# A change to a kernel

A Trainium2 kernel in Tile for eight cores. Each change is traced through the code before it is run; then its result is given, and at the end why.

## The inputs

From the reference program:

~~~python
kernel_name = 'mk_macaron_d1_jaxref_r4_713f3a'
~~~

The reference program's inputs, by name, type and shape, before any split over the cores:

~~~text
L0_attn_x: bfloat16 [8, 512, 256]
L0_attn_Wqkv: bfloat16 [4, 768, 256]
L0_attn_bqkv: bfloat16 [4, 768]
L0_attn_Wo: bfloat16 [4, 256, 256]
L0_attn_bo: bfloat16 [4, 256]
L0_ffn_Wc: bfloat16 [256, 32, 4]
L0_ffn_bc: bfloat16 [32, 4]
L0_ffn_W1: bfloat16 [32, 4, 256, 32]
L0_ffn_b1: bfloat16 [32, 4, 32]
L0_ffn_W2: bfloat16 [32, 4, 256, 32]
L0_ffn_b2: bfloat16 [32, 4, 256]
~~~

## The kernel

This version passes the check below.

~~~python
from contextlib import ExitStack
from concourse import mybir
from concourse.masks import make_identity
from concourse.libnrt import PhysicalAddress, logical_to_physical_core_id
from concourse.replica_groups import get_dma_mask_from_physical
CH = ("core_a", "core_b", "hbm")
BF = mybir.dt.bfloat16
F32 = mybir.dt.float32
ALU = mybir.AluOpType
ACTF = mybir.ActivationFunctionType
AX = mybir.AxisListType
ENG = mybir.EngineType
def input_shard_spec():
    return {
        "L0_attn_x": (CH, None, None),
        "L0_ffn_W1": (CH, None, None, None),
        "L0_ffn_W2": (CH, None, None, None),
        "L0_attn_Wqkv": (("core_a", "core_b"), "hbm", None),
        "L0_attn_Wo": (("core_a", "core_b"), "hbm", None),
    }
def kernel(tc, ins, outs):
    nc = tc.nc
    x = ins["L0_attn_x"]
    out = outs[0]
    with (
        tc.sbuf_pool(name="per", bufs=1) as per,
        tc.sbuf_pool(name="wk", bufs=2) as wk,
        tc.psum_pool(name="ps", bufs=1) as ps,
    ):
        turn = {"A": 0, "B": 0}
        ring = {"A": ("S", "T"), "B": ("Q", "C", "K", "C")}
        nbuf = {"S": 2, "T": 2, "C": 2, "Q": 1, "K": 1}
        def bank(tag, dt=F32, shape=None):
            shape = shape or ([128, 512] if dt == F32 else [128, 1024])
            if tag in turn:
                r = ring[tag]
                t = r[turn[tag] % len(r)]
                turn[tag] += 1
                tag = t
            return ps.tile(shape, dt, name="bk" + tag, tag=tag, bufs=nbuf[tag])
        pid = nc.sync.partition_id()
        w1s = per.tile([128, 16, 64], BF, name="w1s")
        xb = per.tile([128, 4, 256], BF, name="xb")
        wc = per.tile([128, 2, 128], BF, name="wc")
        w2s = per.tile([128, 4, 8, 32], BF, name="w2s")
        tieL = per.tile([128, 128], BF, name="tieL")
        was = per.tile([128, 4, 256], BF, name="was")
        b1 = per.tile([128, 128], BF, name="b1")
        b2 = per.tile([128, 256], BF, name="b2")
        bqkv = per.tile([128, 768], BF, name="bqkv")
        bo = per.tile([128, 256], BF, name="bo")
        nc.vector.memset(tieL[:], 0.0)
        nc.vector.memset(tieL[0:3, :], 1.0)
        nc.vector.memset(bqkv[:], 0.0)
        with tc.manual_schedule(engines={ENG.SP, ENG.Activation}):
            nc.sync.dma_start(out=w1s[:], in_=ins["L0_ffn_W1"][:, :, :, :].rearrange("e s (p h) f -> p (e s) (h f)", h=2))
            nc.scalar.dma_start(out=xb[:], in_=x[0].rearrange("(k p) d -> p k d", p=128))
            nc.sync.dma_start(out=wc[:], in_=ins["L0_ffn_Wc"][:, :, :].rearrange("(h p) e s -> p h (e s)", p=128))
            nc.scalar.dma_start(out=w2s[:].rearrange("p e q f -> p e (q f)"), in_=ins["L0_ffn_W2"][:, :, :, :].rearrange("e s (p q) f -> (s p) e (q f)", q=8))
            nc.sync.dma_start(out=tieL[0:1, :], in_=ins["L0_ffn_bc"][:, :].rearrange("e s -> (e s)").unsqueeze(0))
            nc.sync.dma_start(out=bqkv[0:4, :], in_=ins["L0_attn_bqkv"][:, :])
            nc.sync.dma_start(out=b1[:], in_=ins["L0_ffn_b1"][:, :, :].rearrange("e s f -> e (s f)").unsqueeze(0).to_broadcast([4, 32, 128]))
            nc.sync.dma_start(out=b2[:], in_=ins["L0_ffn_b2"][:, :, :].rearrange("e s d -> (e s) d"))
        order = tc.manual_schedule(engines={ENG.PE, ENG.DVE, ENG.Activation, ENG.Pool})
        order.__enter__()
        W1 = per.tile([128, 8, 1024], BF, name="W1")
        W2 = [per.tile([128, 8, 512], BF, name=f"W2{h}") for h in range(2)]
        WQ = per.tile([128, 8, 768], BF, name="WQ")
        WO = per.tile([128, 8, 256], BF, name="WO")
        ident = per.tile([128, 128], BF, name="ident")
        warm = per.tile([1, 1], F32, name="warm")
        nc.vector.memset(warm[:], 0.0)
        nc.scalar.activation(warm[:], warm[:], ACTF.Exp)
        mhalf = per.tile([128, 2], F32, name="mhalf")
        nc.vector.memset(mhalf[:], -0.5)
        tieF = per.tile([3, 32], F32, name="tieF")
        tieV = per.tile([3, 32], F32, name="tieV")
        tieH = per.tile([3, 32], BF, name="tieH")
        tieR = per.tile([128, 32], BF, name="tieR")
        masks = per.tile([128, 2], F32, name="masks")
        auxm = per.tile([128, 2], F32, name="auxm")
        ablk = [per.tile([128, 32, 4, 8], BF, name=f"ablk{a}") for a in range(2)]
        dmask = per.tile([128, 32], BF, name="dmask")
        bvD = per.tile([128, 2, 4, 128], BF, name="bvD")
        b2p = per.tile([128, 256], BF, name="b2p")
        bop = per.tile([128, 256], F32, name="bop")
        x1r = per.tile([128, 4, 256], F32, name="x1r")
        mpads = [per.tile([128, 2, 272], BF, name=f"mpad{j}") for j in range(4)]
        vps = [per.tile([128, 16, 17], BF, name=f"vp{j}") for j in range(4)]
        x1 = per.tile([128, 4, 256], F32, name="x1")
        x2 = per.tile([128, 4, 256], F32, name="x2")
        x1h = per.tile([128, 4, 256], BF, name="x1h")
        x1l = per.tile([128, 4, 256], BF, name="x1l")
        bof = per.tile([128, 256], F32, name="bof")
        ident2 = per.tile([128, 128], BF, name="ident2")
        xaT = per.tile([128, 2, 4, 128], BF, name="xaT")
        oTs = [per.tile([128, 2, 128], BF, name=f"oT{i}") for i in range(3)]
        oTp = per.tile([128, 2, 128, 4], BF, name="oTp")
        yTs = per.tile([128, 2, 128, 4], BF, name="yTs")
        ym = [per.tile([128, 256], BF, name=f"ym{j}") for j in range(4)]
        ys = [per.tile([128, 8, 256], BF, name=f"ys{j}") for j in range(4)]
        lns = {}
        def ln_t(v, k):
            st = wk.tile([128, 6], F32, name="st", tag="st", bufs=4)
            nc.vector.bn_stats(st[:], v)
            lns["t", k] = st
        def ln_pair(k, eps=1e-5):
            mv = wk.tile([128, 2, 2], F32, name="mvp", tag="mvp", bufs=2)
            for j in range(2):
                nc.vector.bn_aggr(mv[:, j], lns["t", k + j][:])
            ve = wk.tile([128, 2], F32, name="vep", tag="vep", bufs=2)
            nc.vector.tensor_scalar(ve[:], mv[:, :, 1], eps, None, ALU.add)
            rs = wk.tile([128, 2], F32, name="rsp", tag="rsp", bufs=2)
            nc.gpsimd.tensor_tensor(rs[:], ve[:], mhalf[:], ALU.pow)
            for j in range(2):
                lns["m", k + j], lns["r", k + j] = mv[:, j], rs[:, j:j + 1]
        def ln_a(v, o, k):
            nm = wk.tile([128, 1], F32, name="nm", tag="nm", bufs=4)
            nc.vector.scalar_tensor_tensor(nm[:], lns["m", k][:, 0:1], -1.0, lns["r", k], ALU.mult, ALU.mult)
            nc.scalar.activation(o, v, ACTF.Identity, bias=nm[:], scale=lns["r", k])
        def ln_p(v, o, k):
            nc.vector.tensor_scalar(o, v, lns["m", k][:, 0:1], lns["r", k], ALU.subtract, ALU.mult)
        def transposed(xn, k):
            pt = bank("S", BF, [128, 2, 128])
            for h in range(2):
                nc.tensor.transpose(pt[:, h, :], xn[:, k, h * 128:(h + 1) * 128], ident[:])
            return pt
        xn1 = wk.tile([128, 4, 256], BF, name="xn", tag="xn")
        make_identity(nc, ident[:])
        nc.gpsimd.iota(tieF[:], pattern=[[1, 32]], base=0, channel_multiplier=0, allow_small_or_imprecise_dtypes=True)
        nc.vector.memset(dmask[:], 0.0)
        for s in range(4):
            nc.vector.memset(dmask[32 * s:32 * s + 32, 8 * s:8 * s + 8], 1.0)
        nc.vector.tensor_scalar(ident2[:], ident[:], 2.0, None, ALU.mult)
        nc.vector.tensor_scalar(tieV[:], tieF[:], 1e-6 / 31.0, None, ALU.mult)
        nc.vector.tensor_copy(tieH[:], tieV[:])
        nc.vector.memset(tieR[:], 0.0)
        nc.vector.tensor_sub(tieR[0:3, :], tieV[:], tieH[:])
        nc.vector.tensor_copy(tieR[0:2, :], tieH[0:2, :])
        nc.vector.memset(tieR[0:1, :], 1.0)
        idv = ident[:].rearrange("p (r q c) -> p q r c", r=4, q=2)
        for q in range(2):
            nc.vector.tensor_reduce(masks[:, q:q + 1], idv[:, q], AX.XY, ALU.add)
            nc.vector.tensor_reduce(auxm[:, q:q + 1], idv[:, 1 - q, :, 0:1], AX.XY, ALU.add)
        for a in range(2):
            nc.gpsimd.memset(ablk[a][:, 16:32], 0.0)
        w1m = per.tile([128, 4, 2, 4, 32], BF, name="w1m")
        nc.vector.tensor_copy(w1m[:].rearrange("p e h s f -> p e s h f"),
                              w1s[:].rearrange("p (e s) (h f) -> p e s h f", s=4, h=2))
        W1v = W1[:].rearrange("p r (e h q) -> p (r e) h q", e=4, h=2)
        WQv = WQ[:].rearrange("p r (c h q) -> p r c h q", c=3, h=2)
        WOv = WO[:].rearrange("p r (h q) -> p r h q", h=2)
        stack = ExitStack()
        cc = stack.enter_context(tc.collective(replica_groups=[list(range(8))],
                                               shared_outs=[W1[:], W2[0][:], W2[1][:], WQ[:], WO[:]], sems=5))
        def send(j, dst, src):
            inc = cc.remote_dma_broadcast_einops(dst[:], src, remote_sem=cc.sems[j], repeat="R p f -> S p R f")
            return lambda: cc.wait_inc(cc.sems[j], inc, acquire=[dst[:]])
        arrive = send(0, W1, w1m[:].rearrange("p a b c d -> p (a b c d)"))
        arrive()
        w2m = [per.tile([128, 4, 128], BF, name=f"w2m{h}") for h in range(2)]
        def flip_w2(h):
            nc.vector.transpose(out=w2m[h][:], in_=w2s[:, :, 4 * h:4 * h + 4, :].rearrange("p e q f -> p e (q f)"))
        ln_t(xb[:, 0, :], 0)
        ln_t(xb[:, 1, :], 1)
        ln_pair(0)
        ln_t(xb[:, 2, :], 2)
        ln_t(xb[:, 3, :], 3)
        ln_p(xb[:, 0, :], xn1[:, 0, :], 0)
        ln_pair(2)
        ln_p(xb[:, 1, :], xn1[:, 1, :], 1)
        flip_w2(0)
        ln_p(xb[:, 2, :], xn1[:, 2, :], 2)
        ln_p(xb[:, 3, :], xn1[:, 3, :], 3)
        flip_w2(1)
        def send_w2():
            waits = [send(1 + h, W2[h], w2m[h][:].rearrange("p a b -> p (a b)")) for h in range(2)]
            for w in waits:
                w()
            late = [(was[:, 0:3, :], ins["L0_attn_Wqkv"][0].rearrange("(c p) d -> p c d", p=128), was[0:1, 0, 0:1]),
                    (was[:, 3, :], ins["L0_attn_Wo"][0], was[0:1, 3, 0:1]),
                    (bo[:], ins["L0_attn_bo"][:, :].unsqueeze(0).to_broadcast([32, 4, 256]), bo[0:1, 0:1])]
            for d, i, t in late:
                nc.gpsimd.memset(t, 0.0)
            for d, i, t in late:
                nc.sync.dma_start(out=d, in_=i)
            nc.gpsimd.memset(bvD[:], 0.0)
            nc.gpsimd.tensor_copy(b2p[:].rearrange("p (c b) -> p b c", c=8), b2[:].rearrange("p (b c) -> p b c", c=8))
            for j in range(4):
                nc.gpsimd.memset(mpads[j][:], 0.0)
                nc.gpsimd.memset(vps[j][:], 1.0)
            nc.gpsimd.memset(oTp[:], 0.0)
            nc.gpsimd.memset(yTs[:], 0.0)
        def bias_constants():
            pb = bank("A", BF, [128, 2, 4])
            for j in range(2):
                nc.tensor.transpose(pb[:, j, :], bqkv[0:4, (4 + j) * 128:(5 + j) * 128], ident[0:4, 0:4])
            for i in range(4):
                nc.vector.tensor_copy(bvD[:, :, i, i::4], pb[:, 0:2, i:i + 1].to_broadcast([128, 2, 32]))
        def send_wa():
            nc.gpsimd.tensor_scalar(bo[:], bo[:], 0.25, 0.0, ALU.mult, ALU.add)
            pt = bank("A", BF)
            for c in range(4):
                for h in range(2):
                    nc.tensor.transpose(pt[:, (c * 2 + h) * 128:(c * 2 + h + 1) * 128],
                                        was[:, c, h * 128:(h + 1) * 128], ident[:])
            waits = []
            quarter = lambda o, i: nc.scalar.activation(o, i, ACTF.Identity, scale=0.25)
            for j, dst, a, b, copy in ((3, WQ, 0, 768, nc.vector.tensor_copy), (4, WO, 768, 1024, quarter)):
                wam = per.tile([128, b - a], BF, name=f"wam{j}")
                copy(wam[:], pt[:, a:b])
                waits.append(send(j, dst, wam[:]))
            for w in waits:
                w()
            stack.close()
        def fill(tag, n, cold=False):
            b = bank(tag)
            for _ in range(n):
                nc.tensor.matmul(b[:], ident[:], (bqkv[:, 0:512] if cold else W1[:, 0, 0:512]), start=True, stop=True)
        def ffn(src, dst, xn, pre=None, post=None):
            permT = wk.tile([128, 512], BF, name="permT", tag="permT")
            perm = wk.tile([128, 4, 128], BF, name="perm", tag="perm")
            G = [wk.tile([128, 2, 128, 8], BF, name="G", tag="G", bufs=2) for _ in range(2)]
            wb, gb, xnT, ib = {}, {}, {}, {}
            def turn(k):
                wb[k] = bank("C" if pre and k > 1 else "AB"[k // 2])
                pt = wb[k][:, 0:128].bitcast(BF)
                for h in range(2):
                    nc.tensor.transpose(pt[:, h * 128:(h + 1) * 128], xn[:, k, h * 128:(h + 1) * 128], ident[:])
                nc.tensor.matmul(wb[k][:, 128:256].rearrange("p (n t) -> p n t", t=32), tieL[:],
                                 tieR[:].unsqueeze(1).to_broadcast([128, 4, 32]), start=True, stop=False)
                xnT[k] = wk.tile([128, 2, 128], BF, name="xnT", tag="xnT", bufs=4)
                nc.scalar.copy(xnT[k][:].rearrange("p h t -> p (h t)"), pt)
            def logits(k):
                lg = wb[k][:, 128:256].rearrange("p (n t) -> p n t", t=32)
                for h in range(2):
                    nc.tensor.matmul(lg, wc[:, h, :], xnT[k][:, h, :], start=False, stop=(h == 1))
            def pick(*ks):
                mx = {k: wk.tile([128, 4], F32, name="mx", tag="mx", bufs=4) for k in ks}
                lg = {k: wb[k][:, 128:256].rearrange("p (n t) -> p n t", t=32) for k in ks}
                for k in ks:
                    nc.vector.tensor_reduce(mx[k][:], lg[k], AX.X, ALU.max)
                for k in ks:
                    nc.vector.tensor_tensor(permT[:, 128 * k:128 * k + 128].rearrange("p (n t) -> p n t", t=32), lg[k],
                                            mx[k][:].unsqueeze(2).to_broadcast([128, 4, 32]), ALU.is_equal)
            def choose(k):
                pp = wb[k][:, 256:320].bitcast(BF)
                nc.tensor.transpose(pp, permT[:, k * 128:(k + 1) * 128], ident[:])
                nc.scalar.copy(perm[:, k, :], pp)
            def gather_start(a, fills=0):
                if a not in gb:
                    gb[a] = [bank("AB"[a], shape=[128, 2, 2, 128]) for _ in range(4)]
                for _ in range(fills):
                    nc.tensor.matmul(gb[a][0][:].rearrange("p a b c -> p (a b c)"), ident[:], W1[:, 0, 0:512], start=True, stop=True)
            def gather(a):
                gather_start(a)
                for i in range(2):
                    k = 2 * a + i
                    for h in range(2):
                        for j in range(4):
                            nc.tensor.matmul(gb[a][j][:, i, h, :], xn[32 * j:32 * j + 32, k, h::2],
                                             perm[32 * j:32 * j + 32, k, :], start=True, stop=True)
            def spread(a, js=range(4)):
                for j in js:
                    o = G[a][:, :, :, j::4].rearrange("p h e k -> p k h e")
                    if j % 2:
                        nc.scalar.copy(o, gb[a][j][:])
                    else:
                        nc.vector.tensor_copy(o, gb[a][j][:])
            def bias(a):
                ib[a] = [bank("AB"[a]) for _ in range(2)]
                for eb in range(2):
                    p = 64 * a + 32 * eb
                    r = slice(p, p + 32)
                    nc.tensor.matmul(ib[a][eb][:], b1[r], ident[r, p + 16 * eb:p + 16 * eb + 16].unsqueeze(2).to_broadcast([32, 16, 32]),
                                     start=True, stop=False)
            def inner(a, eb):
                for e16 in range(16):
                    e = eb * 16 + e16
                    for h in range(2):
                        nc.tensor.matmul(ib[a][eb][:, e16 * 32:(e16 + 1) * 32], W1v[:, e, h, :],
                                         G[a][:, h, 4 * e:4 * e + 4, :].rearrange("p s n -> p (s n)"),
                                         start=False, stop=(h == 1 and e16 == 15))
                if eb:
                    iv = ib[a][eb][:].rearrange("p (e s n) -> p e s n", e=16, s=4)
                    for s in range(4):
                        nc.scalar.activation(ablk[a][32 * s:32 * s + 32, 16:32, s, :],
                                             iv[32 * s:32 * s + 32, :, s, :], ACTF.Relu)
                else:
                    nc.vector.scalar_tensor_tensor(ablk[a][:, 0:16].rearrange("p e s n -> p e (s n)"),
                                                   ib[a][eb][:].rearrange("p (e q) -> p e q", e=16), 0.0,
                                                   dmask[:].unsqueeze(1).to_broadcast([128, 16, 32]), ALU.max, ALU.mult)
            rpT, rp, sb = {}, {}, {}
            def outer(a, eb, hs=(0, 1), split=False, flip=False):
                jobs = []
                for h in hs:
                    if eb == 0:
                        rpT[a, h] = wk.tile([128, 8, 128], BF, name=f"rpT{h}", tag=f"rpT{h}", bufs=2)
                    rb = bank("AB"[a])
                    for e16 in range(16):
                        e = eb * 16 + e16
                        nc.tensor.matmul(rb[:, e16 * 32:(e16 + 1) * 32], W2[h][:, e // 4, (e % 4) * 128:(e % 4) * 128 + 128],
                                         ablk[a][:, e].rearrange("p s n -> p (s n)"), start=True, stop=True)
                    o = rpT[a, h][:, :, eb * 64:eb * 64 + 64].rearrange("p n e -> p e n")
                    i = rb[:].rearrange("p (e n) -> p e n", n=8)
                    scalar = (eb == 1) != flip if len(hs) == 1 else h
                    jobs.append((nc.scalar.copy if scalar else nc.vector.tensor_copy, o, i))
                for n in ((slice(0, 4), slice(4, 8)) if split else (slice(0, 8),)):
                    for f, o, i in jobs:
                        f(o[:, :, n], i[:, :, n])
            def back(k, hs=(0, 1)):
                a = k // 2
                if k not in rp:
                    rp[k] = wk.tile([128, 4, 256], BF, name="rp", tag="rp", bufs=4)
                for h in hs:
                    tb = bank("AB"[a], BF, [128, 512])
                    for j in range(4):
                        nc.tensor.transpose(tb[:, j * 128:(j + 1) * 128], rpT[a, h][:, 4 * (k % 2) + j, :], ident[:])
                    scalar = k % 2 if len(hs) == 1 else h
                    cp = nc.scalar.copy if scalar else nc.vector.tensor_copy
                    cp(rp[k][:, :, 128 * h:128 * h + 128], tb[:].rearrange("p (j c) -> p j c", j=4))
            def scatter(k):
                sb[k] = bank("AB"[k // 2] if pre else "TQCC"[k], shape=[128, 256])
                if not pre:
                    nc.tensor.matmul(sb[k][:].rearrange("p (c b) -> p c b", c=8), ident2[:], src[:, k, :].rearrange("p (b c) -> p c b", c=8),
                                     start=True, stop=False)
                nc.tensor.matmul(sb[k][:], permT[:, 128 * k:128 * k + 128], b2p[:], start=bool(pre), stop=False)
                for j in range(4):
                    n = 4 * k + j
                    nc.tensor.matmul(sb[k][32 * j:32 * j + 32, :], permT[:, 32 * n:32 * n + 32], rp[k][:, j, :],
                                     start=False, stop=True)
            def add(k):
                nc.vector.scalar_tensor_tensor(dst(k).rearrange("p (b c) -> p b c", c=8), sb[k][:].rearrange("p (c b) -> p b c", c=8), 0.5,
                                               src[:, k, :].rearrange("p (b c) -> p b c", c=8), ALU.mult, ALU.add)
            if pre:
                us, keep, refill = pre
                for k in range(2):
                    ln_t(us[k], k)
                keep(0)
                ln_pair(0)
                for k in range(2, 4):
                    ln_t(us[k], k)
                keep(1)
                ln_pair(2)
                for k in range(2):
                    ln_p(src[:, k, :], xn[:, k, :], k)
                    turn(k)
                for k in range(2, 4):
                    ln_p(src[:, k, :], xn[:, k, :], k)
                logits(0)
                logits(1)
                pick(0, 1)
                turn(2)
                turn(3)
                refill(1)
                choose(0)
                logits(2)
                choose(1)
                logits(3)
                pick(2, 3)
                gather(0)
                gather_start(1, 1)
                choose(2)
                choose(3)
                spread(0)
                gather_start(1, 1)
                gather(1)
                bias(0)
                spread(1)
                inner(0, 0)
                inner(0, 1)
                bias(1)
                outer(0, 0)
                outer(0, 1)
                inner(1, 0)
                back(0)
                inner(1, 1)
                scatter(0)
                add(0)
                outer(1, 0)
                back(1)
                outer(1, 1, split=True)
                scatter(1)
                add(1)
                for k in (2, 3):
                    back(k)
                for k in (2, 3):
                    scatter(k)
                    add(k)
                return
            turn(0)
            turn(1)
            fill("K", 2, True)
            logits(0)
            logits(1)
            pick(0, 1)
            turn(2)
            turn(3)
            fill("K", 2, True)
            choose(0)
            choose(1)
            logits(2)
            logits(3)
            pick(2, 3)
            send_w2()
            gather(0)
            choose(2)
            choose(3)
            spread(0)
            gather(1)
            bias(0)
            spread(1)
            inner(0, 0)
            bias(1)
            inner(0, 1)
            inner(1, 0)
            inner(1, 1)
            bias_constants()
            for a in range(2):
                for eb in range(2):
                    outer(a, eb, (0,))
            for eb in range(2):
                outer(0, eb, (1,), flip=True)
            for k in range(2):
                back(k, (0,))
            send_wa()
            for eb in range(2):
                outer(1, eb, (1,), flip=True)
            for k in range(2):
                back(k, (1,))
            for k in range(2, 4):
                back(k, (0,))
            scatter(0)
            for k in range(2, 4):
                back(k, (1,))
            scatter(1)
            post(0, sb)
            for k in range(2, 4):
                scatter(k)
            post(2, sb)
        xna = wk.tile([128, 4, 256], BF, name="xn", tag="xn")
        def natural(v):
            return v.rearrange("p (b c) -> p b c", c=8)
        def keep1(k, sb):
            nc.scalar.activation(natural(x1[:, k, :]), sb[k][:].rearrange("p (c b) -> p b c", c=8), ACTF.Identity, scale=0.5)
        late = []
        def before_attention(k0, sb):
            for k in (k0, k0 + 1):
                ln_t(sb[k][:], k)
            ln_pair(k0, 4e-5)
            if k0 == 0:
                keep1(0, sb)
                keep1(1, sb)
                return
            fill("K", 4)
            def turn_a(m, copy):
                pt = transposed(xna, m)
                copy(xaT[:, :, :, 32 * m:32 * m + 32].rearrange("p h i m -> p h m i"),
                     pt[:].rearrange("p h (m i) -> p h m i", i=4))
                if m == 0:
                    fill("K", 1)
            def norm_a(k, f):
                f(sb[k][:].rearrange("p (c b) -> p b c", c=8), natural(xna[:, k, :]), k)
            norm_a(1, ln_a)
            norm_a(0, ln_p)
            turn_a(0, nc.scalar.copy)
            norm_a(3, ln_a)
            norm_a(2, ln_p)
            turn_a(1, nc.vector.tensor_copy)
            turn_a(2, nc.vector.tensor_copy)
            turn_a(3, nc.scalar.copy)
            late.extend(lambda k=k: keep1(k, sb) for k in (2, 3))
        ffn(xb, None, xn1, post=before_attention)
        def split(k):
            v = slice(k, k + 2)
            nc.gpsimd.tensor_copy(x1h[:, v], x1[:, v])
            nc.gpsimd.tensor_tensor(x1r[:, v], x1[:, v], x1h[:, v], ALU.subtract)
        split(0)
        qkb, vbs, q0s, kxs, q2s, pTs, obs, s1, s2, mts, os_, kps = ({} for _ in range(12))
        def kq(i):
            if i:
                b = bank("Q", shape=[128, 4, 128])
                qk = [b[:, g, :] for g in range(4)]
            else:
                b = [bank("T", shape=[128, 2, 128]) for _ in range(2)]
                qk = [b[g // 2][:, g % 2, :] for g in range(4)]
            for g in range(4):
                if g < 2:
                    nc.tensor.matmul(qk[g], bqkv[:, g * 128:(g + 1) * 128], ident[:, i:i + 1].to_broadcast([128, 128]),
                                     start=True, stop=False)
                for h in range(2):
                    nc.tensor.matmul(qk[g], WQv[:, 2 * i + g // 3, g % 3, h, :], xaT[:, h, i, :],
                                     start=(g >= 2 and h == 0), stop=(h == 1))
            qkb[i] = b
        def kq_out(i):
            qk = qkb[i]
            q0 = wk.tile([128, 2, 2, 128], BF, name="q0", tag="q0", bufs=4)
            kx = wk.tile([128, 2, 2, 128], BF, name="kx", tag="kx", bufs=4)
            q0s[i], kxs[i] = q0, kx
            if i == 0:
                kp = wk.tile([128, 2, 128], BF, name="kp", tag="kp", bufs=1)
                nc.scalar.copy(kp[:], qk[1][:])
                kps[0] = kp[:]
                for u in range(2):
                    nc.gpsimd.tensor_scalar(kx[:, u], kps[0], masks[:, u:u + 1], auxm[:, u:u + 1], ALU.mult, ALU.add)
                    nc.vector.tensor_scalar(q0[:, u], qk[0][:], masks[:, u:u + 1], None, ALU.mult)
                return
            c = wk.tile([128, 4, 128], BF, name="qkc", tag="qkc", bufs=4)
            nc.scalar.copy(c[:], qk[:])
            kps[i] = c[:, 2:4]
            for u in range(2):
                if i == 1:
                    nc.vector.tensor_scalar(q0[:, u], c[:, 0:2], masks[:, u:u + 1], None, ALU.mult)
                else:
                    nc.gpsimd.tensor_scalar(q0[:, u], c[:, 0:2], masks[:, u:u + 1], 0.0, ALU.mult, ALU.add)
                nc.gpsimd.tensor_scalar(kx[:, u], c[:, 2:4], masks[:, u:u + 1], auxm[:, u:u + 1], ALU.mult, ALU.add)
        def val(i, fills=0):
            b = bank("K")
            vbs[i] = b[:, 0:256]
            for _ in range(fills):
                nc.tensor.matmul(b[:], ident[:], W1[:, 0, 0:512], start=True, stop=True)
            for h in range(2):
                nc.tensor.matmul(vbs[i].rearrange("p (c e) -> p c e", c=2), xaT[:, h, i, :], WQv[:, 2 * i + 1, 1:3, h, :],
                                 start=(h == 0), stop=(h == 1))
        def bias_row(cs):
            if 0 in cs:
                vbs["b"] = bank("K", shape=[128, 256])
            b = vbs["b"]
            for c in cs:
                for h in range(2):
                    nc.tensor.matmul(b[:].rearrange("p (c e) -> p c e", c=2), bvD[:, h, c, :], WOv[:, 2 * c:2 * c + 2, h, :],
                                     start=(c == 0 and h == 0), stop=(c == 3 and h == 1))
            if 3 in cs:
                nc.scalar.copy(bof[:], b[:])
        def val_out(i):
            nc.scalar.copy(vps[i][:, :, 0:16], vbs[i].rearrange("p (h e) -> p h e", e=16))
        def scores(f, w, g, v, tag="T", mid=None):
            one, two = [], []
            if 0 <= f < 4:
                s1[f, w] = [bank("S") for _ in range(2)]
                one = [(s1[f, w][r], 2 * w + r, q0s[f], kps[f].unsqueeze(1).to_broadcast([128, 2, 2, 128])) for r in range(2)]
            if 0 <= g < 4:
                s2[g, v] = [bank(tag) for _ in range(2)]
                two = [(s2[g, v][r], 2 * v + r, kxs[g], q2s[g]) for r in range(2)]
            for n, jobs in enumerate(list(zip(one, two)) if one and two else [[j] for j in one] if mid else [one + two]):
                if n and mid:
                    mid()
                for b in range(2):
                    for u in range(2):
                        sl = (b * 2 + u) * 128
                        for sb, r, lhs, rhs in jobs:
                            p = slice(32 * r, 32 * r + 32)
                            nc.tensor.matmul(sb[:, sl:sl + 128], lhs[p, u, b, :], rhs[p, u, b, :], start=True, stop=True)
        def first_out(i, w, r2):
            r = 2 * w + r2
            nc.vector.tensor_reduce(mpads[i][:, :, 32 * r + 16:32 * r + 16 + 129:128].rearrange("p u b -> p b u"),
                                    s1[i, w][r2][:].rearrange("p (b u k) -> p b u k", b=2, u=2), AX.X, ALU.max, negate=True)
        def shift_start(i, fills=0):
            b = bank("C")
            for _ in range(fills):
                nc.tensor.matmul(b[:], ident[:], W1[:, 0, 0:512], start=True, stop=True)
            mts[i] = b[:, 0:256].bitcast(BF)
        def shift(i):
            if i not in mts:
                shift_start(i)
            for u in range(2):
                for b in range(2):
                    nc.tensor.transpose(mts[i][:, (u * 2 + b) * 128:(u * 2 + b + 1) * 128],
                                        mpads[i][:, u, 16 * u + b * 128:16 * u + b * 128 + 128], ident[:])
        def shift_out(i):
            q2 = wk.tile([128, 2, 2, 128], BF, name="q2", tag="q2")
            nc.vector.tensor_tensor(q2[:].rearrange("p u b t -> p (u b t)"), mts[i], q0s[i][:].rearrange("p u b t -> p (u b t)"), ALU.add)
            q2s[i] = q2
        def second_out(i, w):
            for r2 in range(2):
                pT = wk.tile([128, 512], BF, name="pT", tag="pT", bufs=16)
                nc.scalar.activation(pT[:], s2[i, w][r2][:], ACTF.Exp, scale=0.25)
                pTs[i, 2 * w + r2] = pT
        def weigh_start(i, tag="C", fills=0):
            b = bank(tag)
            for _ in range(fills):
                nc.tensor.matmul(b[:], ident[:], W1[:, 0, 0:512], start=True, stop=True)
            obs[i] = b[:, 0:272].rearrange("p (h e) -> p h e", e=17)
        def weigh(i, w, tag="C"):
            if i not in obs or (i == 3 and w):
                weigh_start(i, tag)
            for r in (2 * w, 2 * w + 1):
                for b in range(2):
                    for u in range(2):
                        sl = (b * 2 + u) * 128
                        hd = 8 * b + 2 * r + u
                        nc.tensor.matmul(obs[i][:, hd, :], pTs[i, r][:, sl:sl + 128], vps[i][:, hd, :], start=True, stop=True)
        def weigh_out(i):
            ob = obs[i]
            rc = wk.tile([128, 16], F32, name="rc", tag="rc")
            nc.vector.reciprocal(rc[:], ob[:, :, 16])
            o = wk.tile([128, 16, 16], BF, name="o", tag="o")
            nc.vector.tensor_tensor(o[:], ob[:, :, 0:16], rc[:].unsqueeze(2).to_broadcast([128, 16, 16]), ALU.mult)
            os_[i] = o
        def weigh_half(w):
            ob = obs[3].rearrange("p (b w x) e -> p b w x e", b=2, w=2)[:, :, w]
            rc = wk.tile([128, 2, 4], F32, name="rch", tag="rch")
            nc.vector.reciprocal(rc[:], ob[:, :, :, 16])
            if w == 0:
                os_[3] = wk.tile([128, 16, 16], BF, name="o", tag="o")
            nc.vector.tensor_tensor(os_[3][:].rearrange("p (b w x) e -> p b w x e", b=2, w=2)[:, :, w], ob[:, :, :, 0:16],
                                    rc[:].unsqueeze(3).to_broadcast([128, 2, 4, 16]), ALU.mult)
        def turn_o(i, tag="C"):
            ot = bank(tag, BF, [128, 2, 128])
            for h in range(2):
                nc.tensor.transpose(ot[:, h, :], os_[i][:, 8 * h:8 * h + 8, :].rearrange("p a b -> p (a b)"), ident[:])
            nc.scalar.copy(oTp[:, :, :, 3] if i == 3 else oTs[i][:], ot[:])
        ubs = []
        ubanks = []
        def project_start(t):
            b = bank(t, shape=[128, 2, 256])
            ubs.extend(b[:, j, :] for j in range(2))
            ubanks.append(b)
        def warm_up(n):
            for _ in range(n):
                nc.tensor.matmul(ubanks[-1][:].rearrange("p a b -> p (a b)"), ident[:], W1[:, 0, 0:512], start=True, stop=True)
        def project_more(u, parts):
            b = ubanks[u]
            for p in parts:
                nc.tensor.matmul(b[:], ident[:], (x1h, x1l)[p][:, 2 * u:2 * u + 2], start=(p == 0), stop=False)
        def project(i, tag, copy, fills=0):
            b = bank(tag)
            for _ in range(fills):
                nc.tensor.matmul(b[:], ident[:], W1[:, 0, 0:512], start=True, stop=True)
            z = b[:, 0:256].rearrange("p (c m) -> p c m", c=2)
            for c in range(2):
                for h in range(2):
                    nc.tensor.matmul(z[:, c, :], WOv[:, 2 * i + c, h, :], oTs[i][:, h, :], start=(h == 0), stop=(h == 1))
            copy(yTs[:, :, :, i], z)
        def unpermute(ks):
            for k in ks:
                for c in range(2):
                    nc.tensor.matmul(ubs[k][:, 128 * c:128 * c + 128],
                                     yTs[:, c, 32 * k:32 * k + 32, :].rearrange("p a b -> p (a b)"), ident[:],
                                     start=False, stop=(c == 1 and k % 2 == 1))
        def project_last(ks):
            for k in ks:
                for h in range(2):
                    nc.tensor.matmul(ubs[k].rearrange("p (c e) -> p c e", c=2),
                                     oTp[:, h, 32 * k:32 * k + 32, :].rearrange("p a b -> p (a b)"),
                                     WOv[:, 6:8, h, :], start=False, stop=False)
        def at(f, i, *a):
            if 0 <= i < 4:
                f(i, *a)
        kq(0)
        kq_out(0)
        for f in late:
            f()
        kq(1)
        scores(0, 0, 9, 1)
        first_out(0, 0, 0)
        first_out(0, 0, 1)
        kq_out(1)
        val(0)
        val_out(0)
        bias_row((0, 1))
        scores(0, 1, 9, 0)
        kq(2)
        first_out(0, 1, 0)
        first_out(0, 1, 1)
        kq_out(2)
        for f in range(1, 4):
            scores(f, 0, f - 2, 1)
            first_out(f, 0, 0)
            shift(f - 1)
            shift_out(f - 1)
            first_out(f, 0, 1)
            at(second_out, f - 2, 1)
            if f == 1:
                kq(3)
                split(2)
            if f == 2:
                val(1)
                val_out(1)
                project_start("Q")
            if f == 3:
                val(3)
                val_out(3)
            scores(f, 1, f - 1, 0, mid=(lambda: project_more(0, (f - 2,))) if f > 1 else None)
            if f == 2:
                val(2)
            first_out(f, 1, 0)
            first_out(f, 1, 1)
            second_out(f - 1, 0)
            if f == 1:
                kq_out(3)
                bias_row((2, 3))
                nc.gpsimd.tensor_tensor(bop[:], bof[:], bo[:], ALU.add)
                for k in range(4):
                    nc.gpsimd.tensor_tensor(x1l[:, k], x1r[:, k], bop[:], ALU.add)
            if f == 2:
                val_out(2)
        for w in range(2):
            weigh(0, w, "K")
        shift_start(3, 1)
        scores(9, 0, 2, 1)
        second_out(2, 1)
        shift(3)
        weigh_out(0)
        shift_out(3)
        weigh_start(1, "C", 2)
        scores(9, 0, 3, 0, "S")
        second_out(3, 0)
        weigh(1, 0)
        weigh(1, 1)
        weigh_out(1)
        scores(9, 0, 3, 1)
        second_out(3, 1)
        weigh(2, 0)
        weigh(2, 1)
        weigh_out(2)
        turn_o(0)
        turn_o(1, "S")
        weigh(3, 0, "S")
        weigh_half(0)
        project_start("K")
        project_more(1, (0,))
        weigh(3, 1, "T")
        weigh_half(1)
        turn_o(2)
        project(0, "S", nc.vector.tensor_copy)
        project(1, "T", nc.scalar.copy)
        turn_o(3)
        project(2, "C", nc.vector.tensor_copy)
        project_more(1, (1,))
        project_last((0, 1))
        unpermute((0, 1))
        project_last((2, 3))
        unpermute((2, 3))
        idle = bank("S")
        def refill(n):
            for _ in range(n):
                nc.tensor.matmul(idle[:], ident[:], W1[:, 0, 0:512], start=True, stop=True)
        refill(6)
        def keep(j):
            nc.scalar.activation(x2[:, 2 * j:2 * j + 2], ubanks[j][:], ACTF.Identity)
        ov = out[:, :, :].rearrange("r (k p) d -> p r k d", p=128)
        with tc.collective(replica_groups=[list(range(8))], shared_outs=[t[:] for t in ys], sems=4) as cc:
            xn2 = wk.tile([128, 4, 256], BF, name="xn", tag="xn")
            ffn(x2, lambda k: ym[k][:], xn2, pre=(ubs, keep, refill))
            order.__exit__(None, None, None)
            cc.wait_entry_barrier(synchronizes=[t[:] for t in ys])
            for j in range(4):
                for arm in tc.SwitchCoreId([ENG.Pool], n=128):
                    rank = arm.logical % 8
                    phys = [logical_to_physical_core_id(arm.logical - rank + r, arm.node_id_4) for r in range(8)]
                    mask = [get_dma_mask_from_physical(p, phys[0]) for p in phys]
                    if rank:
                        pa = PhysicalAddress.from_phys(phys[0])
                        cc.remote_dma(ys[j][:, rank, :], ym[j][:], remote_sem=cc.sems[j], pid=pa.pnc, routing_id=pa.rid,
                                      dma_engine_mask=mask[rank])
                    else:
                        cc.wait_inc(cc.sems[j], sum(m.bit_count() for m in mask[1:]), acquire=[ys[j][:]])
            with tc.If(pid == 0):
                for j in range(4):
                    nc.sync.dma_start(out=ov[:, 0, j, :], in_=ym[j][:])
                    nc.sync.dma_start(out=ov[:, 1:8, j, :], in_=ys[j][:, 1:8, :])
~~~

## The check

Each version is built for the chip and then run in the instruction-level simulator with its race detector on. The run must end, and the outputs must be finite and agree with the reference within bounds. A version can fail by a data race, a semaphore race, a deadlock, NaN or inf, wrong values, a read of memory that it has not written, or a refusal by the build. The simulator fills memory that was never written with NaN and refuses most reads of bytes that still belong to an earlier tile. Tile gives a tile its slot at its first write; tiles of one tag take their slots in the order in which the code first writes them, while other ready work may be reordered; a deadlock over slots is found when the kernel is built. The race detector takes semaphore waits and drains, with what follows from them, as order. Queue order serves between TensorE's matmuls and transposes, except in the row-tile case below; on another engine it does not order a compute instruction's write after an earlier compute instruction's read, whatever the distance. It also counts as data races, when nothing orders them, two engines on one PSUM bank and 32-partition quadrant, reads included; two matmuls from different row tiles of one tiling mode into one bank and quadrant; and two Pool instructions in which different Q7 cores both read or both write the same 16 partitions, the cores being counted from each operand's start partition. A wait on an engine's compute instruction covers its earlier compute instructions. Most reads of SBUF or PSUM bytes last written under another tensor's name are refused, padding included.

## Change 1, to the kernel above

~~~diff
--- before.py
+++ after.py
@@ -79,8 +79,8 @@
         tieR = per.tile([128, 32], BF, name="tieR")
         masks = per.tile([128, 2], F32, name="masks")
         auxm = per.tile([128, 2], F32, name="auxm")
-        ablk = [per.tile([128, 32, 4, 8], BF, name=f"ablk{a}") for a in range(2)]
-        dmask = per.tile([128, 32], BF, name="dmask")
+        ablk = per.tile([128, 32, 4, 16], BF, name="ablk")
+        dmask = per.tile([128, 64], BF, name="dmask")
         bvD = per.tile([128, 2, 4, 128], BF, name="bvD")
         b2p = per.tile([128, 256], BF, name="b2p")
         bop = per.tile([128, 256], F32, name="bop")
@@ -130,7 +130,7 @@
         nc.gpsimd.iota(tieF[:], pattern=[[1, 32]], base=0, channel_multiplier=0, allow_small_or_imprecise_dtypes=True)
         nc.vector.memset(dmask[:], 0.0)
         for s in range(4):
-            nc.vector.memset(dmask[32 * s:32 * s + 32, 8 * s:8 * s + 8], 1.0)
+            nc.vector.memset(dmask[32 * s:32 * s + 32, 16 * s:16 * s + 16], 1.0)
         nc.vector.tensor_scalar(ident2[:], ident[:], 2.0, None, ALU.mult)
         nc.vector.tensor_scalar(tieV[:], tieF[:], 1e-6 / 31.0, None, ALU.mult)
         nc.vector.tensor_copy(tieH[:], tieV[:])
@@ -142,8 +142,8 @@
         for q in range(2):
             nc.vector.tensor_reduce(masks[:, q:q + 1], idv[:, q], AX.XY, ALU.add)
             nc.vector.tensor_reduce(auxm[:, q:q + 1], idv[:, 1 - q, :, 0:1], AX.XY, ALU.add)
-        for a in range(2):
-            nc.gpsimd.memset(ablk[a][:, 16:32], 0.0)
+        for b in (1, 3):
+            nc.gpsimd.memset(ablk[:, 8 * b:8 * b + 8], 0.0)
         w1m = per.tile([128, 4, 2, 4, 32], BF, name="w1m")
         nc.vector.tensor_copy(w1m[:].rearrange("p e h s f -> p e s h f"),
                               w1s[:].rearrange("p (e s) (h f) -> p e s h f", s=4, h=2))
@@ -220,7 +220,7 @@
         def ffn(src, dst, xn, pre=None, post=None):
             permT = wk.tile([128, 512], BF, name="permT", tag="permT")
             perm = wk.tile([128, 4, 128], BF, name="perm", tag="perm")
-            G = [wk.tile([128, 2, 128, 8], BF, name="G", tag="G", bufs=2) for _ in range(2)]
+            G = wk.tile([128, 2, 128, 16], BF, name="G", tag="G", bufs=1)
             wb, gb, xnT, ib = {}, {}, {}, {}
             def turn(k):
                 wb[k] = bank("C" if pre and k > 1 else "AB"[k // 2])
@@ -262,65 +262,61 @@
                                              perm[32 * j:32 * j + 32, k, :], start=True, stop=True)
             def spread(a, js=range(4)):
                 for j in js:
-                    o = G[a][:, :, :, j::4].rearrange("p h e k -> p k h e")
+                    o = G[:, :, :, 8 * a + j:8 * a + 8:4].rearrange("p h e k -> p k h e")
                     if j % 2:
                         nc.scalar.copy(o, gb[a][j][:])
                     else:
                         nc.vector.tensor_copy(o, gb[a][j][:])
-            def bias(a):
-                ib[a] = [bank("AB"[a]) for _ in range(2)]
-                for eb in range(2):
-                    p = 64 * a + 32 * eb
-                    r = slice(p, p + 32)
-                    nc.tensor.matmul(ib[a][eb][:], b1[r], ident[r, p + 16 * eb:p + 16 * eb + 16].unsqueeze(2).to_broadcast([32, 16, 32]),
+            def bias():
+                for b in range(4):
+                    ib[b] = bank("A")
+                    r = slice(32 * b, 32 * b + 32)
+                    nc.tensor.matmul(ib[b][:], b1[r], ident[r, 40 * b:40 * b + 8].unsqueeze(2).to_broadcast([32, 8, 64]),
                                      start=True, stop=False)
-            def inner(a, eb):
-                for e16 in range(16):
-                    e = eb * 16 + e16
+            def inner(b):
+                for e8 in range(8):
+                    e = 8 * b + e8
                     for h in range(2):
-                        nc.tensor.matmul(ib[a][eb][:, e16 * 32:(e16 + 1) * 32], W1v[:, e, h, :],
-                                         G[a][:, h, 4 * e:4 * e + 4, :].rearrange("p s n -> p (s n)"),
-                                         start=False, stop=(h == 1 and e16 == 15))
-                if eb:
-                    iv = ib[a][eb][:].rearrange("p (e s n) -> p e s n", e=16, s=4)
+                        nc.tensor.matmul(ib[b][:, e8 * 64:(e8 + 1) * 64], W1v[:, e, h, :],
+                                         G[:, h, 4 * e:4 * e + 4, :].rearrange("p s n -> p (s n)"),
+                                         start=False, stop=(h == 1 and e8 == 7))
+                if b % 2:
+                    iv = ib[b][:].rearrange("p (e s n) -> p e s n", e=8, s=4)
                     for s in range(4):
-                        nc.scalar.activation(ablk[a][32 * s:32 * s + 32, 16:32, s, :],
+                        nc.scalar.activation(ablk[32 * s:32 * s + 32, 8 * b:8 * b + 8, s, :],
                                              iv[32 * s:32 * s + 32, :, s, :], ACTF.Relu)
                 else:
-                    nc.vector.scalar_tensor_tensor(ablk[a][:, 0:16].rearrange("p e s n -> p e (s n)"),
-                                                   ib[a][eb][:].rearrange("p (e q) -> p e q", e=16), 0.0,
-                                                   dmask[:].unsqueeze(1).to_broadcast([128, 16, 32]), ALU.max, ALU.mult)
-            rpT, rp, sb = {}, {}, {}
-            def outer(a, eb, hs=(0, 1), split=False, flip=False):
-                jobs = []
-                for h in hs:
-                    if eb == 0:
-                        rpT[a, h] = wk.tile([128, 8, 128], BF, name=f"rpT{h}", tag=f"rpT{h}", bufs=2)
-                    rb = bank("AB"[a])
-                    for e16 in range(16):
-                        e = eb * 16 + e16
-                        nc.tensor.matmul(rb[:, e16 * 32:(e16 + 1) * 32], W2[h][:, e // 4, (e % 4) * 128:(e % 4) * 128 + 128],
-                                         ablk[a][:, e].rearrange("p s n -> p (s n)"), start=True, stop=True)
-                    o = rpT[a, h][:, :, eb * 64:eb * 64 + 64].rearrange("p n e -> p e n")
-                    i = rb[:].rearrange("p (e n) -> p e n", n=8)
-                    scalar = (eb == 1) != flip if len(hs) == 1 else h
-                    jobs.append((nc.scalar.copy if scalar else nc.vector.tensor_copy, o, i))
-                for n in ((slice(0, 4), slice(4, 8)) if split else (slice(0, 8),)):
-                    for f, o, i in jobs:
-                        f(o[:, :, n], i[:, :, n])
-            def back(k, hs=(0, 1)):
-                a = k // 2
+                    nc.vector.scalar_tensor_tensor(ablk[:, 8 * b:8 * b + 8].rearrange("p e s n -> p e (s n)"),
+                                                   ib[b][:].rearrange("p (e q) -> p e q", e=8), 0.0,
+                                                   dmask[:].unsqueeze(1).to_broadcast([128, 8, 64]), ALU.max, ALU.mult)
+            rpT = [wk.tile([128, 16, 128], BF, name=f"rpT{h}", tag=f"rpT{h}", bufs=1) for h in range(2)]
+            rp, sb = {}, {}
+            def outer(b, h, scalar, halves=False):
+                rb = bank("A" if b > 1 else "B")
+                for e8 in range(8):
+                    e = 8 * b + e8
+                    nc.tensor.matmul(rb[:, e8 * 64:(e8 + 1) * 64], W2[h][:, e // 4, (e % 4) * 128:(e % 4) * 128 + 128],
+                                     ablk[:, e].rearrange("p s n -> p (s n)"), start=True, stop=True)
+                f = nc.scalar.copy if scalar else nc.vector.tensor_copy
+                o = rpT[h][:, :, 32 * b:32 * b + 32].rearrange("p n e -> p e n")
+                i = rb[:].rearrange("p (e n) -> p e n", n=16)
+                if not halves:
+                    f(o, i)
+                    return
+                f(o[:, :, 0:8], i[:, :, 0:8])
+                return lambda: f(o[:, :, 8:16], i[:, :, 8:16])
+            def back(k, hs=(0, 1), tag=None):
                 if k not in rp:
                     rp[k] = wk.tile([128, 4, 256], BF, name="rp", tag="rp", bufs=4)
                 for h in hs:
-                    tb = bank("AB"[a], BF, [128, 512])
+                    tb = bank(tag or "AB"[k // 2], BF, [128, 512])
                     for j in range(4):
-                        nc.tensor.transpose(tb[:, j * 128:(j + 1) * 128], rpT[a, h][:, 4 * (k % 2) + j, :], ident[:])
+                        nc.tensor.transpose(tb[:, j * 128:(j + 1) * 128], rpT[h][:, 4 * k + j, :], ident[:])
                     scalar = k % 2 if len(hs) == 1 else h
                     cp = nc.scalar.copy if scalar else nc.vector.tensor_copy
                     cp(rp[k][:, :, 128 * h:128 * h + 128], tb[:].rearrange("p (j c) -> p j c", j=4))
             def scatter(k):
-                sb[k] = bank("AB"[k // 2] if pre else "TQCC"[k], shape=[128, 256])
+                sb[k] = bank("BBAA"[k] if pre else "TQCC"[k], shape=[128, 256])
                 if not pre:
                     nc.tensor.matmul(sb[k][:].rearrange("p (c b) -> p c b", c=8), ident2[:], src[:, k, :].rearrange("p (b c) -> p c b", c=8),
                                      start=True, stop=False)
@@ -365,26 +361,28 @@
                 spread(0)
                 gather_start(1, 1)
                 gather(1)
-                bias(0)
                 spread(1)
-                inner(0, 0)
-                inner(0, 1)
-                bias(1)
-                outer(0, 0)
-                outer(0, 1)
-                inner(1, 0)
-                back(0)
-                inner(1, 1)
+                bias()
+                for b in range(4):
+                    inner(b)
+                rest = []
+                for b in range(4):
+                    for h in range(2):
+                        rest.append(outer(b, h, h, b > 0))
+                back(0, tag="B")
+                for f in rest[2:4]:
+                    f()
                 scatter(0)
                 add(0)
-                outer(1, 0)
-                back(1)
-                outer(1, 1, split=True)
+                for f in rest[4:6]:
+                    f()
+                back(1, tag="B")
+                for f in rest[6:8]:
+                    f()
                 scatter(1)
                 add(1)
                 for k in (2, 3):
                     back(k)
-                for k in (2, 3):
                     scatter(k)
                     add(k)
                 return
@@ -408,28 +406,20 @@
             choose(3)
             spread(0)
             gather(1)
-            bias(0)
             spread(1)
-            inner(0, 0)
-            bias(1)
-            inner(0, 1)
-            inner(1, 0)
-            inner(1, 1)
+            bias()
+            for b in range(4):
+                inner(b)
             bias_constants()
-            for a in range(2):
-                for eb in range(2):
-                    outer(a, eb, (0,))
-            for eb in range(2):
-                outer(0, eb, (1,), flip=True)
-            for k in range(2):
+            for b in range(4):
+                outer(b, 0, b % 2)
+            for k in range(4):
                 back(k, (0,))
             send_wa()
-            for eb in range(2):
-                outer(1, eb, (1,), flip=True)
+            for b in range(4):
+                outer(b, 1, 1 - b % 2)
             for k in range(2):
                 back(k, (1,))
-            for k in range(2, 4):
-                back(k, (0,))
             scatter(0)
             for k in range(2, 4):
                 back(k, (1,))
~~~

### Trace

1. The diff, in order.
- `ablk`: two [128,32,4,8] tiles become one [128,32,4,16]. `dmask` grows from 32 to 64 columns, with ones at `16*s:16*s+16`.
- Pool memsets now cover `ablk[:, 8*b:8*b+8]` for b = 1, 3.
- `G`: two tiles at bufs=2 become one [128,2,128,16] at bufs=1. `spread` indexes `8*a + j:8*a + 8:4`.
- `bias()` takes four "A" banks. `inner(b)` runs 8 experts of 64 columns.
- `rpT`: two [128,16,128] tiles at bufs=1. `outer(b, h, scalar, halves)` uses "A" for b>1, else "B", and may return a deferred second-half copy.
- `back` gains a `tag`. `scatter` uses `"BBAA"[k]` when `pre`.
- Both schedules in `ffn` are reordered.

2. Space. `ablk` is 32·4·16·2 = 4096 B against 2·2048. `G` is 2·128·16·2 = 8192 B against 2·4096. Each `rpT` tag is 16·128·2 = 4096 B against 2·2048. `dmask` adds 64 B. Growth is negligible.

3. Is every expert's mask correct? Even b writes all of `ablk[:, 8*b:8*b+8]` as max(x,0)·dmask, the mask being [128,64] broadcast to [128,8,64]. Partitions 32s..32s+31 keep columns 16s..16s+15, which is (s, n) with n=16. Odd b (experts 8..15 and 24..31) writes only diagonal blocks with Relu, and exactly those ranges are zeroed by `for b in (1, 3)`. Off-diagonal zeros survive the first `ffn` call because nothing else writes them. Every byte that `outer` reads is written. The DVE instruction has one PSUM input, `ib[b]`; `dmask` is in SBUF. Legal.

4. Gather indices. `gb[a][j][:, i]` holds n = 4(2a+i)+j = 8a+4i+j. The slice for a=0, j=0 is 0,4; for a=0, j=3 (3:8:4) it is 3,7; for a=1, j=3 (11:16:4) it is 11,15. All sixteen n are filled by `spread(0)` and `spread(1)`, both issued before `inner`. With bufs=1, the second call's first write in `spread(0)` waits for the first call's `inner` reads, long past. Closed.

5. Bias. `b1` row 32b+e holds expert e's bias in each of four replicas. `ident[r, 40*b:40*b+8]` picks columns 32b+8b onward, hence experts 8b..8b+7; for b=3 it is 120:128, in bounds. The output is 8·64 = 512 fp32, one bank, and `start=True` covers all columns. The PSUM page of the Trainium skill says a matmul without the first flag adds where the bit is set, so the `inner` matmuls accumulate properly. Do different row tiles share a bank? Each b has its own `ib[b]`; a reused `gb[0]` bank is freed only after `spread(0)` has read it, which is a semaphore wait. Closed.

6. `outer` and `back` layout. `rb` column e8·64+s·16+n splits into "(e n)", n=16, e = 4·e8+s, 32 values. It lands at `rpT[h][:, n, 32*b+e]`, global column 4·expert+s as before. `back` reads `rpT[h][:, 4*k+j, :]`, and n = 4k+j agrees.

7. First call, banks. Ring A alternates S,T (four physical slots); ring B is Q,C,K,C.
- A: `turn` 0,1; `gather(0)` 2–5; `bias` 6–9; `bias_constants` 10 (S, replacing `ib[0]`, read by `inner(0)`); `outer` b=2,3 at 11 (T), 12 (S), after `ib[1]`, `ib[2]` were read; `back` 13, 14; `pt` 15; `outer` 16, 17; `back` 18, 19. Every displaced tile has its copy earlier in program order.
- B: 0,1 Q,C; `gather(1)` 2–5 K,C,Q,C after `choose(2)`, `choose(3)`; `outer` 6 K, 7 C; `back` 8 Q, 9 C; `outer` 10 K, 11 C; `back` 12 Q, 13 C.
- `scatter(0)` takes T after `outer(3,1)` was copied; `scatter(1)` takes Q after `back(2,(1,))` was copied; scatters 2, 3 take C, freed likewise.
`back(0,(0,))` needs all four column blocks of `rpT[0]`; the four `outer(b,0,...)` copies precede it. `rp` uses four buffers for four k.

8. Second call. A starts at 20, B at 14. `turn(0)`, `turn(1)` take S,T beside `idle`; `gather(0)` takes 22–25 after `refill(1)`. `gather_start(1, 1)` creates K,C,Q,C but writes only the K tile before `choose(2)`, so wb[2], wb[3] on C do not block; K was `ubanks[1]`, already read by `keep(1)`. `bias` takes A 26–29.

9. Do the deferred halves make a slot cycle? `outer` b=0 takes B 18 (K), 19 (C), copied whole. b=1 takes 20 (Q), 21 (C), half pending. b=2,3 take A 30–33, half pending, filling S and T. `back(0, tag="B")` takes 22 (K) and 23 (C): K was freed by `outer(0,0)`; one C was freed by `outer(0,1)`. It needs n=0..3, inside the 0:8 halves of all b. `rest[2:4]` then frees Q and C. `scatter(0)` takes 24 (Q). `back(1)` reads n=4..7, takes 25 (C), 26 (K), both free. `scatter(1)` takes 27 (C). `back(2)` takes 28 (Q) after `add(0)`, and 29 (C). `scatter(2)` takes A 34 (S) after `rest[4:8]`. `back(3)` takes 30 (K), 31 (C); `scatter(3)` takes 35 (T). No cycle.

10. Do the halves race or leave stale data? The list holds None only at indices 0,1 (b=0); the slices called are 2:4, 4:6, 6:8. Each lambda closes over its own call's `f, o, i`. n=8..15 is first read by `back(2)`, after `rest[6:8]`. Each `rb` bank has a single reader engine (DVE for h=0, ACT for h=1), and the same engine reads its second half; the next writer waits for release. Tile's tracking orders partial `rpT` writes against the transposes. Closed.

11. `send_wa` moves behind `back(2)`, `back(3)`; its sends, waits and semaphores are unchanged, and `WQ`, `WO` are first read in `kq` and `bias_row`, later still.

12. Weighing: no fault was found. The riskiest access is `back(0, tag="B")` while six banks keep a pending half; it is closed by b=0 being copied whole (`b > 0` as `halves`), which frees one K and one C. The forecast is a pass.

Verdict before the run: it passes the check (chance of passing: 88 in 100).

### Result

The version passed the check.

## Why change 1 passed

A near version deadlocked:

~~~text
concourse.bass_interp.DeadlockException: Deadlock detected!
Tile bkS_1519 (needed by I-1520, InstMatmult from kernel.py::323) is waiting for a slot of tag 'S' of pool 'ps' (bufs=2); all of that tag's slots are held by bkS_1464, bkS_1484.
If the tiles on a line above must be live at the same time, raise bufs= for their tag or give some of them another tag.
Core 0, ins I-1521, InstMatmult from kernel.py::326 deadlocked waiting for instruction I-1520, InstMatmult from kernel.py::323 to start in instruction I-1521
Core 0, ins I-1522, InstMatmult from kernel.py::326 deadlocked waiting for instruction I-1521, InstMatmult from kernel.py::326 to start in instruction I-1522
[cut]
~~~

From that version to this one:

~~~diff
--- before.py
+++ after.py
@@ -317,5 +317,5 @@
                     cp(rp[k][:, :, 128 * h:128 * h + 128], tb[:].rearrange("p (j c) -> p j c", j=4))
             def scatter(k):
-                sb[k] = bank("AB"[k // 2] if pre else "TQCC"[k], shape=[128, 256])
+                sb[k] = bank("BBAA"[k] if pre else "TQCC"[k], shape=[128, 256])
                 if not pre:
                     nc.tensor.matmul(sb[k][:].rearrange("p (c b) -> p c b", c=8), ident2[:], src[:, k, :].rearrange("p (b c) -> p c b", c=8),
~~~

The delicate place is the second `ffn` call, where `outer(b, h, h, b > 0)` leaves six banks with an uncopied half when `back(0, tag="B")` follows, and four of them still when `scatter(0)` does.

Ring A stands at 30 there: `outer` for b=2 and b=3 takes 30–33, S,T,S,T, so both S and both T slots are held. They are freed only by `rest[4:6]` and `rest[6:8]`, which come after `scatter(0)` and `add(0)`.

The line that keeps it right is `sb[k] = bank("BBAA"[k] if pre else "TQCC"[k], shape=[128, 256])`. `scatter(0)` takes B 24, the Q bank that `rest[2:4]` has just released; `scatter(1)` takes B 27, a C slot, after `rest[2:4]` and `back(0)` have copied out B 21 and B 23. Only `scatter(2)` and `scatter(3)` return to A, after all of `rest`.

The near version had `"AB"[k // 2]`, so `scatter(0)` asked for A 34, an S slot. Its message says `bkS_1519` waits while `bkS_1464` and `bkS_1484` hold tag S: by the ring's count these are A 30 and A 32, the b=2 and b=3 banks of h=0. Their second copies run on VectorE, in manual order behind `add(0)`, which needs `scatter(0)`: a cycle.

The deciding rule, that a slot stays held until its last reader, comes from the message and the code.

On a chip. No chip run of this version is shown, and a pass in the simulator leaves that open.

The trace in hindsight. The forecast was right. Step 9 decided it: it ran ring B by hand through the deferred halves, placed `scatter(0)` on Q after `rest[2:4]`, and found S and T filled by A 30–33, the very occupancy that stops the near version. Step 12 names `back(0, tag="B")` as the riskiest access; the near run shows the choice of bank in `scatter` to be just as narrow, and step 9 covers it. The pass settles the doubts about slot cycles and about the order of the deferred halves of steps 9 and 10 for the check only.

To carry over. When a change defers part of a PSUM bank's evacuation, list which slots stay held at each later allocation, and check that no tile requested before the deferred copies draws on a tag whose slots all wait for copies queued behind that tile's own consumer.
